# A change to a kernel

A Trainium2 kernel in raw Bass. Each change is traced through the code before it is run; then its result is given, and at the end why.

## The inputs

From the reference program:

~~~python
kernel_name = 'mk_perceiver_d1_seqx_r8_0be8db'
~~~

The reference program's inputs, by name, type and shape:

~~~text
x: float32 [1, 64, 512]
ctx_4096: float32 [1, 6272, 512]
L0_xattn_Wq: float32 [512, 4096]
L0_xattn_bq: float32 [4096]
L0_xattn_Wkv: float32 [512, 2048]
L0_xattn_bkv: float32 [2048]
L0_xattn_Wo: float32 [4096, 512]
L0_xattn_bo: float32 [512]
L0_attn_codes_attn: int32 [4, 512, 512]
L0_attn_scales_attn: float32 [4, 512, 8]
L0_attn_codes_gu: int32 [2, 1792, 512]
L0_attn_scales_gu: float32 [2, 1792, 8]
L0_attn_codes_down: int32 [512, 1792]
L0_attn_scales_down: float32 [512, 28]
L0_attn_lora_A_h: float32 [6, 16, 512]
L0_attn_lora_A_down: float32 [16, 1792]
L0_attn_lora_B_attn: float32 [4, 512, 16]
L0_attn_lora_B_gu: float32 [2, 1792, 16]
L0_attn_lora_B_down: float32 [512, 16]
L0_ffn_W_base: float32 [512, 512]
L0_ffn_b_base: float32 [512]
L0_ffn_enc0: float32 [32, 512]
L0_ffn_enc1: float32 [8, 512]
L0_ffn_coefs0: float32 [3, 512, 32]
L0_ffn_coefs1: float32 [3, 512, 8]
L0_ffn_mask0: bool [3, 512, 32]
L0_ffn_mask1: bool [3, 512, 8]
~~~

## The kernel

This version passes the check below. Parts that the changes do not touch are left out, as marked.

~~~python
from contextlib import ExitStack
import numpy as np
import concourse.bass as bass
from concourse import mybir
ALU = mybir.AluOpType
ACT = mybir.ActivationFunctionType
AX_X = mybir.AxisListType.X
F32 = mybir.dt.float32
F32R = mybir.dt.float32r
I32 = mybir.dt.int32
U16 = mybir.dt.uint16
U8 = mybir.dt.uint8
BF16 = mybir.dt.bfloat16
P = 128
HID = 512
KT = HID // P
TOK = 64
KEYS = 6272
D = 128
NKV = 8
G = 4
NH = NKV * G
ROWS = G * TOK
RT = ROWS // P
CT = 7
CHUNK = CT * P
NCH = KEYS // CHUNK
HALF = CHUNK // 2
SCALE = float(1.0 / np.sqrt(D))
FFN = 1792
FT = FFN // P
RANK = 16
R0, R1, NEXP = 32, 8, 3
RR = R0 + R1
QBLK = 64
NF4 = [-1.0, -0.6961928009986877, -0.5250730514526367, -0.39491748809814453, -0.28444138169288635,
       -0.18477343022823334, -0.09105003625154495, 0.0, 0.07958029955625534, 0.16093020141124725,
       0.24611230194568634, 0.33791524171829224, 0.44070982933044434, 0.5626170039176941,
       0.7229568362236023, 1.0]
TW = 512
def lines_above():
    return [(NF4[p + 1] - NF4[p], NF4[p] - (NF4[p + 1] - NF4[p]) * p) for p in (8, 10, 12, 14)]
def lines_below():
    slopes = [NF4[p] - NF4[p + 1] for p in (0, 2, 4)] + [(NF4[5] - NF4[7]) / 2.0]
    return [(a, -NF4[p] - a * p) for a, p in zip(slopes, (0, 2, 4, 6))]
LINES = lines_above() + lines_below()
ATT_TILES = 4 * KT
GU_COLS = 2 * FFN // TW
GU_TILES = KT * GU_COLS
NT = ATT_TILES + GU_TILES + FT
EXTRA = NT - NCH * NKV
PIECE = CHUNK // 4
PIECES = KT * (CHUNK // PIECE)
PT_TILES = 4
PLACES = 5
FIRST_WQ_PIECE = 5
def ctx_piece(s, pair, place):
    if s > 0:
        piece = PLACES * pair + place
    elif pair == 0:
        piece = (0, 1, PIECES, 2, 3)[place]
    else:
        piece = PLACES * pair + place - 1
    return piece if piece < PIECES and s < NCH - 1 else None
EPS = 1e-5
HIGHEST = 3.0e38
def split_matmuls(nc, out, hi, lo, rhi, rlo, start=True, stop=True):
    nc.tensor.matmul(out, hi, rhi, start=start, stop=False)
    nc.tensor.matmul(out, hi, rlo, start=False, stop=False)
    return nc.tensor.matmul(out, lo, rhi, start=False, stop=stop)
def wait_apart(eng, sem, value, passed):
    eng.wait_ge(sem, value)
    eng.sem_inc(passed, 1)
def perceiver_block(nc, x, ctx_t, wq, bq, wkv, bk, bv, wo, bo, codes, scales, lora_a, lora_a_down, lora_b,
                    lora_b_down, w_base, b_base, enc, coefs, mask, fourier, ident_in, out):
    with ExitStack() as top:
        def sem(name):
            return top.enter_context(nc.semaphore(name))
        where = {}
        def sb(stack, name, shape, dt):
            handle = stack.enter_context(nc.sbuf_tensor(name, shape, dt))
            where[name] = nc.sbuf_base - 4 * int(np.prod(shape[1:]))
            return handle
        def psum(stack, name, shape):
            return stack.enter_context(nc.psum_tensor(name, shape, F32))
        weights = nc.dram_tensor("expanded_weights", [NT - EXTRA, P, TW], F32).ap()
        ident = sb(top, "ident", [P, P], F32)
        acc = sb(top, "acc", [P, NKV, RT, D], F32)
        denom = sb(top, "denom", [P, NKV, RT], F32)
        mins = sb(top, "mins", [P, NKV, RT, 4], F32)
        bv_sb = sb(top, "bv_sb", [P, NKV], F32)
        phase1 = ExitStack()
        wkv_hi = sb(phase1, "wkv_hi", [P, KT, 2 * NKV * D], F32R)
        wkv_lo = sb(phase1, "wkv_lo", [P, KT, 2 * NKV * D], F32R)
        q_hi = sb(phase1, "q_hi", [P, NKV, ROWS], F32R)
        q_lo = sb(phase1, "q_lo", [P, NKV, ROWS], F32R)
        bk_sb = sb(phase1, "bk_sb", [P, NKV], F32)
        even_hi = sb(phase1, "ctx_even_hi", [P, KT, CHUNK], F32R)
        even_lo = sb(phase1, "ctx_even_lo", [P, KT, CHUNK], F32R)
        whole(nc, ctx_t, x, wq, bq, wkv, bk, bv, codes, scales, weights, wo, bo, lora_a, lora_a_down, lora_b, lora_b_down,
              w_base, b_base, enc, coefs, mask, fourier, ident_in, out, ident, acc, denom, mins, bk_sb, bv_sb, wkv_hi,
              wkv_lo, q_hi, q_lo, even_hi, even_lo, where, sem, sb, psum)
        phase1.close()
def whole(nc, ctx_t, x, wq, bq, wkv, bk, bv, codes, scales, weights, wo, bo, lora_a, lora_a_down, lora_b, lora_b_down,
          w_base, b_base, enc, coefs, mask, fourier, ident_in, out, ident, acc, denom, mins, bk_sb, bv_sb, wkv_hi,
          wkv_lo, q_hi, q_lo, even_hi, even_lo, where, sem, sb, psum):
    with ExitStack() as st:
        ctx_st = sb(st, "ctx_st", [P, PIECE], F32)
        ctx_hi = [even_hi, sb(st, "ctx_odd_hi", [P, KT, CHUNK], F32R)]
        ctx_lo = [even_lo, sb(st, "ctx_odd_lo", [P, KT, CHUNK], F32R)]
        v_hi = sb(st, "v_hi", [P, CT, 2 * D], F32R)
# ... lines 112 to 119 left out
        o_t = sb(st, "o_t", [P, ROWS], F32)
# ... lines 121 to 138 left out
        pt_psum, pt_rounded, pt_split = sem("pt_psum"), sem("pt_rounded"), sem("pt_split")
        o_psum, o_out, ot_psum, ot_added = sem("o_psum"), sem("o_out"), sem("ot_psum"), sem("ot_added")
        code_in, scale_in = sem("code_in"), sem("scale_in")
        code_narrow, offsets_ready = sem("code_narrow"), sem("offsets_ready")
# ... lines 143 to 146 left out
        NB = NCH * NKV
        ACT_LINES = ((2, 2), (5, 5), (1, 1), (4, 4))
        SPLIT_TILE = 4
        def value_tiles(i):
            if i in (0, NB - 2):
                return range(CT)
            if i in (1, NB - 1):
                return range(0)
            return range(SPLIT_TILE) if i % 2 == 0 else range(SPLIT_TILE, CT)
# ... lines 156 to 166 left out
        def v_use(s, h, t):
            return kv_number["v", (NKV * s + h) // 2, t]
        def k_use(s, h, c):
            return kv_number["k", NKV * s + h, c]
        LAST_KV = v_use(NCH - 1, NKV - 2, CT - 1)
        def v_bank(i, t):
            if i == NB - 2 and t >= SPLIT_TILE:
                return 1 - t % 2
            return t % 2
        LATE_QUERY = 6
        def query_place(h):
            return p_o[:, 0:TW // 2] if h < LATE_QUERY else p_ot[:, 0:TW // 2]
        def k_place(h, c):
            return p_s[:, 0, 0:HALF] if c == 0 else p_kv[:, h % 2, 0:HALF]
        def s_place(h, c, r):
            return p_s[:, r, 0:HALF] if c == 0 else p_kv[:, r if h % 2 == 0 else 1 - r, 0:HALF]
        RING_ODD = 6
        WB = RING_ODD + 4 * (NKV // 2)
        WO_SLOTS = NH // 2
        SLOTS = (NH + NT - EXTRA) // 2 + KT // 2
        ITEMS = SLOTS + KT // 2
        GU_FIRST = ATT_TILES
        GU_PAIRS = GU_COLS // 2
        GU_STEPS = GU_PAIRS + 1
        LAST = GU_COLS - 1
        UPPER = slice(TOK, 2 * TOK)
        LOWER = slice(0, TOK)
        FOUR = range(WO_SLOTS + 3 * KT // 2, WO_SLOTS + 3 * KT // 2 + KT // 2)
        AHEAD = ((0, 3), (3, 6), (6, 9), (9, 12), (12, 14), (14, 16), (16, 18), (18, 22))
        SUMMED = range(WO_SLOTS, WO_SLOTS + 3 * KT // 2)
        LAST_I = NB - 1
        def over(name, shape, place, skip=0):
            return nc.alloc_sbuf_tensor_at(name, shape, F32, offset=where[place] + skip)
        wkv_raw = over("wkv_raw", [P, KT, 2 * NKV * D], "wkv_lo")
        ctx_raw = over("ctx_raw", [P, KT, CHUNK], "ctx_even_lo")
# ... lines 202 to 217 left out
        ring_lo = over("ring_lo", [P, KT, 2 * NKV * D], "wkv_lo")
        def place_in_turn(place, tensors):
            got, skip = [], 0
            for name, shape in tensors:
                got.append(over(name, shape, place, skip))
                skip += -(-4 * int(np.prod(shape[1:])) // 32) * 32
            return got
# ... lines 225 to 245 left out
        WO_BANK, TURN_BANK, RANK_BANK, QKV_BANK, DOWN_BANK = 2, 3, 4, 5, 7
        GU_BANKS = (5, 6, 2)
# ... lines 248 to 254 left out
        q_psum, q_out, q_turned, q_biased = sem("q_psum"), sem("q_out"), sem("q_turned"), sem("q_biased")
# ... lines 256 to 263 left out
        HALF_COLS = [slice(i * TW // 2, (i + 1) * TW // 2) for i in range(2)]
        HALVES = (LOWER, UPPER)
# ... lines 266 to 275 left out
        def tile_quarters(n):
            m = n % WB
            if m < RING_ODD:
                return ring_odd[:, m].rearrange("p t (b c) -> p (t b) c", b=2)
            pair, which = divmod(m - RING_ODD, 4)
            slab = ring_hi if which % 2 == 0 else ring_lo
            first = (which // 2 * NKV + 2 * pair) * D
            return slab[:, :, first:first + 2 * D]
        def last_use(m):
            if m < RING_ODD:
                return v_use(NCH - 2, NKV - 2, CT - 1)
            pair, which = divmod(m - RING_ODD, 4)
            if which < 2:
                return k_use(NCH - 1, 2 * pair, 1)
            return v_use(NCH - 1, 2 * pair, CT - 1)
        def tile_of(n, j):
            return tile_quarters(n)[:, 2 * j:2 * j + 2]
        def as_quarters(bank):
            return bank.rearrange("p (b c) -> p b c", b=2)
        def tile_number(n, j):
            tile = 2 * n - NH - (KT if n > FOUR[-1] else 0)
            pair, k = divmod((tile - GU_FIRST) // 2, KT)
            if tile >= GU_FIRST and pair < GU_PAIRS:
                return GU_FIRST + 2 * KT * pair + KT * j + k
            return tile + j
        def tile_source(n, j):
# ... lines 302 to 308 left out
        SECOND_KEY = NKV
        def wkv_piece(slab, w):
            if w == 0 or w == SECOND_KEY:
                return slab[:, :, (w // NKV) * D:(w // NKV + 1) * D]
            first = (w % 2 * NKV + w // 2 * 2) * D
            return slab[:, :, first:first + 2 * D]
        def wkv_turn(w):
            return 2 if w == SECOND_KEY else w if w < 2 else w + 1
        FIRST_PARTS = ((0, 0, 1), (0, 1, 1), (1, 0, 2), (2, 0, 1), (2, 1, 1), (3, 0, 1), (3, 1, 1))
        FIRST_DONE = ((1, 2), (3, 3), (4, 5), (6, 7))
        def place_of(k):
            return 2 * (k % 2) + k // 2
        TURNS = ("z", "a", "y", "z2")
        def step(name):
            if name not in names:
                names[name] = sem(name)
            return names[name]
        block = st.enter_context(nc.Block())
        @block.sync
        def _(sp):
            def load_ctx(s, piece, first=False):
                if not first:
                    sp.wait_ge(ctx_split, PIECES * (s - 1) + piece)
                k, q = piece // 4, piece % 4
                sp.dma_start(ctx_st[:], ctx_t[s, k, :, q * PIECE:(q + 1) * PIECE]).then_inc(ctx_in, 16)
            def codes_of(n, first=False):
                if not first:
                    sp.wait_ge(code_narrow, n)
                sp.dma_start(code[:], codes[n]).then_inc(code_in, 16)
            def scales_of(n, first=False):
                if not first:
                    sp.wait_ge(scaled, n)
                for b in range(2):
                    sp.dma_start(scale[b * QBLK:(b + 1) * QBLK, :],
                                 scales[n, b].partition_broadcast(QBLK)).then_inc(scale_in, 16)
# ... lines 344 to 354 left out
            def tile_out(n):
                sp.wait_ge(scaled, n + 1)
                sp.dma_start(weights[n], slots[:, 3, :]).then_inc(weight_out, 16)
            def move_probs(i):
                if i > 0:
                    sp.wait_ge(pt_psum, 4 * i)
                for r in range(RT):
                    sp.wait_ge(exp_ready, 2 * i + 1 + r)
                    sp.dma_start(probs_r[:, r].bitcast(F32), probs[:, r]).then_inc(probs_moved, 16)
            def ring_slots(h):
                first, end = AHEAD[h]
                sp.wait_ge(kv_psum, max(last_use(m) for m in range(first, end)) + 1)
                for n in range(first, end):
                    load_slot(n)
            def load_wq(h):
                if h >= 2:
                    sp.wait_ge(q_psum, h - 1)
                sp.dma_start(wq_sb[h % 2][:], wq[:, :, h * TW:(h + 1) * TW]).then_inc(wq_in[h % 2], 16)
            def load_wkv(w):
                sp.dma_start(wkv_piece(wkv_raw, w), wkv_piece(wkv, w)).then_inc(wkv_in[w], 16)
# ... lines 375 to 387 left out
            def chunk(s, last):
                for pair in range(NKV // 2):
                    n = NKV * s + 2 * pair
                    start = n == 0
                    def load(place):
                        piece = ctx_piece(s, pair, place)
                        if piece is not None:
                            load_ctx(s + 1, piece, start and piece == 0)
                    end = last and pair == NKV // 2 - 1
                    if start:
                        load_wq(3)
# ... lines 399 to 427 left out
                    if last:
                        ring_slots(2 * pair)
                    if last and pair == 0:
                        for dst, src in ((co, coefs), (mk, mask)):
                            sp.dma_start(dst[:], src).then_inc(coef_in, 16)
# ... lines 433 to 436 left out
                    if end:
                        ring_slots(2 * pair + 1)
                        for dst, src in rows:
                            sp.dma_start(dst, src).then_inc(rows_in, 16)
# ... lines 441 to 451 left out
                    if last and not end:
                        ring_slots(2 * pair + 1)
            chunk(0, False)
            for s in range(1, NCH - 1):
# ... lines 456 to 469 left out
        def _(pool):
            def split_ctx(s, piece, half):
                n, k = PIECES * (s - 1) + piece, piece // 4
                keys = slice(piece % 4 * PIECE, (piece % 4 + 1) * PIECE)
                wait_apart(pool, ctx_rounded, n + 1, pool_passed)
                nc.gpsimd.tensor_tensor(ctx_lo[half][:, k, keys], ctx_st[:], ctx_hi[half][:, k, keys].bitcast(F32),
                                        ALU.subtract).then_inc(ctx_split, 1)
            def narrow(n, first=False):
                wait_apart(pool, code_in, 16 * (n + 1), pool_passed)
                if not first:
                    wait_apart(pool, act_lines, 4 * n, pool_passed)
                    wait_apart(pool, pool_lines, 4 * n, pool_passed)
                nc.gpsimd.tensor_copy(code16[:], code[:]).then_inc(code_narrow, 1)
            def line(j, slot):
                nc.gpsimd.tensor_scalar(slots[:, slot, :], code16[:], LINES[j][0], LINES[j][1], ALU.mult,
                                        ALU.add).then_inc(pool_lines, 1)
# ... lines 486 to 493 left out
            def last_lines(n):
                wait_apart(pool, merged, 6 * n + 2, pool_passed)
                line(7, 1)
                line(6, 3)
            def join(n):
# ... lines 499 to 505 left out
                if n == NB:
                    wait_apart(pool, w_used, WO_SLOTS + len(FOUR), pool_passed)
                place = slots[:, 3, :] if n < NB else extra[:, n - NB, :]
                nc.gpsimd.tensor_tensor(place, slots[:, 0, :], scale[:], ALU.mult).then_inc(scaled, 1)
            def sum_coefs():
                wait_apart(pool, coef_in, 32, pool_passed)
# ... lines 512 to 537 left out
            def chunk(s, par, last):
                for pair in range(NKV // 2):
                    n = NKV * s + 2 * pair
                    def split(place):
                        piece = ctx_piece(s, pair, place)
                        if piece is not None:
                            split_ctx(s + 1, piece, 1 - par)
                    if s == 0 and pair == 2:
                        wait_apart(pool, q_split, NKV, pool_passed)
                        nc.gpsimd.memset(acc[:, NKV // 2:NKV], 0.0).then_inc(cleared, 1)
                    if last and pair == 1:
                        sum_coefs()
                    end = last and pair == NKV // 2 - 1
                    last_lines(n)
                    narrow(n + 1)
                    split(0)
                    add_rowsum(n, 2 * pair)
                    split(1)
                    join(n)
# ... lines 557 to 560 left out
                    split(3)
                    add_rowsum(n + 1, 2 * pair + 1)
                    if end:
                        wait_apart(pool, kv_psum, LAST_KV + 1, pool_passed)
# ... lines 565 to 592 left out
        def _(pe):
            def project_keys(place, half, h, c, k):
                cols = slice(h * D, (h + 1) * D)
                keys = slice(c * HALF, (c + 1) * HALF)
                m = split_matmuls(nc, place, wkv_hi[:, k, cols], wkv_lo[:, k, cols],
                                  ctx_hi[half][:, k, keys], ctx_lo[half][:, k, keys],
                                  start=(k == 0), stop=(k == KT - 1))
                if k == KT - 1:
                    m.then_inc(kv_psum, 1)
            def turn_output(i):
                pe.wait_ge(o_out, i + 1)
                if i == 0:
                    pe.wait_ge(q_biased, NKV)
                else:
                    pe.wait_ge(ot_added, i)
                for r in range(RT):
                    m = nc.tensor.transpose(p_ot[:, r * D:(r + 1) * D], o_t[:, r * P:(r + 1) * P], ident[:])
                m.then_inc(ot_psum, 1)
            def turn_probs(i, c):
                if i < NB - 1:
                    pe.wait_ge(probs_moved, 32 * (i + 1))
                else:
                    pe.wait_ge(exp_ready, 2 * i + 2)
                if 4 * i + c >= 2:
                    pe.wait_ge(pt_split, 4 * i + c - 1)
                for t in range(2 * c, min(2 * c + 2, CT)):
                    for r in range(RT):
                        col = (t % 2) * ROWS + r * P
                        keys = slice(t * P, (t + 1) * P)
                        if i < NB - 1:
                            m = nc.tensor.transpose(p_t[:, c % 2, col:col + P].bitcast(F32R), probs_r[:, r, keys], ident_r[:])
                        else:
                            m = nc.tensor.transpose(p_t[:, c % 2, col:col + P], probs[:, r, keys], ident[:])
                m.then_inc(pt_psum, 1)
            def query_product(h):
                pe.wait_ge(wq_in[h % 2], 16 * (h // 2 + 1))
                if h >= LATE_QUERY:
                    pe.wait_ge(q_biased, h)
                elif h >= 1:
                    pe.wait_ge(q_out, h)
                for k in range(KT):
                    for i in range(2):
                        m = nc.tensor.matmul(query_place(h)[HALVES[i], :], xt[:, k], wq_sb[h % 2][:, k, HALF_COLS[i]],
                                             start=(k == 0), stop=(k == KT - 1))
                m.then_inc(q_psum, 1)
            def query_turn(h):
                pe.wait_ge(q_out, h + 1)
                if h >= 1:
                    pe.wait_ge(q_biased, h)
                for k in range(2):
                    m = nc.tensor.transpose(p_ot[:, ROWS + k * P:ROWS + (k + 1) * P], q_part[:, k * D:(k + 1) * D], ident[:])
                m.then_inc(q_turned, 1)
# ... lines 645 to 655 left out
            def value_tile(i, h, half, t):
                use = kv_number["v", i // 2, t]
                pe.wait_ge(scores_out, 4 * i + 4)
                pe.wait_ge(kv_split, use - 1)
                pair = h // 2 * 2
                cols = slice((NKV + pair) * D, (NKV + pair + 2) * D)
                for k in range(KT):
                    keys = slice(t * P, (t + 1) * P)
                    m = split_matmuls(nc, p_kv[:, v_bank(i, t), 0:2 * D], ctx_hi[half][:, k, keys],
                                      ctx_lo[half][:, k, keys], wkv_hi[:, k, cols], wkv_lo[:, k, cols],
                                      start=(k == 0), stop=(k == KT - 1))
                m.then_inc(kv_psum, 1)
            def weigh_values(i, first, last):
                if first == 0 and i > 0:
                    pe.wait_ge(o_out, i)
                pe.wait_ge(pt_split, 4 * i + (2 if last <= PT_TILES else 4))
                pe.wait_ge(kv_split, kv_number["v", i // 2, last - 1] + 1)
                d = slice((i % 2) * D, (i % 2 + 1) * D)
                for t in range(first, last):
                    m = split_matmuls(nc, p_o[:, 0:ROWS], v_hi[:, t, d], v_lo[:, t, d], pt_hi[:, t % PT_TILES],
                                      pt_lo[:, t % PT_TILES], start=(t == 0), stop=(t == CT - 1))
                if last == CT:
                    m.then_inc(o_psum, 1)
            used = [0]
            def next_slot():
                n = used[0]
                used[0] += 1
                pe.wait_ge(w_in[n % WB], 32 * (n // WB + 1))
                return n
# ... lines 685 to 691 left out
            def stream_apart(bank, lhs, first):
                n = next_slot()
                for j in range(2):
                    m = nc.tensor.matmul(as_quarters(bank[HALVES[j], :]), lhs, tile_of(n, j), start=first, stop=False)
                m.then_inc(w_used, 1)
            def turn(src, dst):
                for k in range(2):
                    m = nc.tensor.transpose(dst[:, k * P:(k + 1) * P], src[:, k * P:(k + 1) * P], ident[:])
                m.then_inc(step("turned"), 1)
            def mean_and_turn(n, src):
                pe.wait_ge(step("rows"), n + 1)
                nc.tensor.matmul(pb[RANK_BANK][:, 2 * P:2 * P + TOK], row_sums[:, n:n + 1].broadcast_to([P, P]),
                                 two_idents[:], start=True, stop=True).then_inc(step("mean_psum"), 1)
                turn(src, pb[TURN_BANK])
            def swap_moments(n):
                pe.wait_ge(step("moments"), n + 1)
                for i in range(2):
                    m = nc.tensor.matmul(pb[TURN_BANK][HALVES[i], 3 * P:3 * P + 6], ident[:, HALVES[1 - i]],
                                         stats[:, n, 0], start=True, stop=True)
                m.then_inc(step("swapped"), 1)
            def into_rank(dst, lhs, rhs, name):
                for k in range(len(lhs)):
                    m = nc.tensor.matmul(dst, lhs[k], rhs[k], start=(k == 0), stop=(k == len(lhs) - 1))
                m.then_inc(step(name), 1)
# ... lines 716 to 721 left out
                    m = nc.tensor.transpose(pb[h % 2][:, r * P:(r + 1) * P], acc[:, h, r, :], ident[:])
                m.then_inc(attn_turned, 1)
            def add_low_rank(bank, lhs, rhs):
                for i in range(2):
                    m = nc.tensor.matmul(bank[HALVES[i], 0:TW // 2], lhs, rhs[:, HALF_COLS[i]], start=False, stop=True)
                return m
            def project_out(h, half=None):
                pe.wait_ge(attn_t, h + 1)
                for g in range(0, G, 2) if half is None else (2 * half,):
                    stream(wo_psum, [ot[:, h, (g + j) * TOK:(g + j + 1) * TOK] for j in range(2)], h + g == 0,
                           h == NKV - 1 and g == G - 2)
            def next_keys(i, h, half, c):
                nh, nhalf = (h + 1, half) if h + 1 < NKV else (0, 1 - half)
                if c == 0:
                    pe.wait_ge(scores_out, 4 * i + 1)
                else:
                    pe.wait_ge(scores_out, 4 * i + 4)
                    pe.wait_ge(kv_split, kv_number["k", i, 1] - 1)
                for k in range(KT):
                    project_keys(k_place(h, c), nhalf, nh, c, k)
            def first_block(h, half):
                scores(0, h)
                query_product(1)
                pe.wait_ge(wkv_split, wkv_turn(1) + 1)
                for t in value_tiles(0):
                    if t == 0:
                        query_turn(1)
                    if t == 2:
                        query_product(2)
                    if t == 4:
                        query_turn(2)
                    if t == 5:
                        query_product(3)
                    value_tile(0, h, half, t)
                query_turn(3)
                query_product(4)
                pe.wait_ge(wkv_split, wkv_turn(SECOND_KEY) + 1)
                next_keys(0, h, half, 0)
                query_turn(4)
                query_product(5)
                next_keys(0, h, half, 1)
            def block_work(s, h, half):
                i = NKV * s + h
                scores(i, h)
                if i == 1:
                    query_turn(5)
                    pe.wait_ge(ident_r_in, 16)
                if i == 2:
                    query_product(7)
                turn_probs(i - 1, 0)
                turn_probs(i - 1, 1)
                if s == 0 and h + 1 < NKV:
                    pe.wait_ge(wkv_split, wkv_turn((h + 1) // 2 * 2) + 1)
                if h + 1 == NKV:
                    pe.wait_ge(ctx_split, PIECES * (s + 1))
                next_keys(i, h, half, 0)
                if i == 2:
                    query_turn(7)
                weigh_values(i - 1, 0, SPLIT_TILE)
                turn_probs(i - 1, 2)
                turn_probs(i - 1, 3)
                if i > 2:
                    turn_output(i - 2)
                if s == 0 and h % 2 == 0:
                    pe.wait_ge(wkv_split, wkv_turn(h + 1) + 1)
                for t in value_tiles(i)[:SPLIT_TILE]:
                    value_tile(i, h, half, t)
                if i == 2:
                    turn_output(0)
                next_keys(i, h, half, 1)
                if i == 1:
                    query_product(6)
                weigh_values(i - 1, SPLIT_TILE, CT)
                if i == 1:
                    query_turn(6)
                for t in value_tiles(i)[SPLIT_TILE:]:
                    value_tile(i, h, half, t)
            def last_block():
                i = NB - 1
                scores(i, NKV - 1)
                turn_probs(i - 1, 0)
                turn_probs(i - 1, 1)
                turn_output(i - 2)
                pe.wait_ge(scores_out, 4 * NB)
                turn_attention(0)
                turn_attention(1)
                project_out(0)
                weigh_values(i - 1, 0, SPLIT_TILE)
                turn_probs(i - 1, 2)
                turn_probs(i - 1, 3)
                project_out(1)
                weigh_values(i - 1, SPLIT_TILE, CT)
                turn_attention(2)
                turn_probs(i, 0)
                turn_attention(3)
                project_out(2)
                turn_output(i - 1)
                turn_probs(i, 1)
                turn_attention(4)
                project_out(3)
                weigh_values(i, 0, SPLIT_TILE)
                turn_probs(i, 2)
                turn_probs(i, 3)
                project_out(4)
            pe.wait_ge(cleared, 1)
            for _ in range(8):
                nc.tensor.matmul(p_t[:, 0, 0:2 * P], acc[:, 0, 0, :], acc[:, 0, :, :].rearrange("p r d -> p (r d)"),
                                 start=True, stop=True)
            pe.wait_ge(wkv_split, 1)
            for k in range(KT):
                for c in range(2):
                    pe.wait_ge(first_split, FIRST_DONE[k][c])
                    project_keys(k_place(NKV - 1, c), 0, 0, c, k)
                if k == 0:
                    pe.wait_ge(ident_in_sb, 16)
                    pe.wait_ge(xhat_ready, 1)
                    for kx in range(KT):
                        t = nc.tensor.transpose(p_ot[:, kx * TOK:(kx + 1) * TOK], xhat[:, kx * P:(kx + 1) * P],
                                                ident[0:TOK, 0:TOK])
                    t.then_inc(xt_psum, 1)
            pe.wait_ge(xt_ready, 1)
            query_product(0)
            query_turn(0)
            first_block(0, 0)
            for s in range(NCH):
# ... lines 847 to 860 left out
            project_out(5, 0)
            turn_output(NB - 1)
            project_out(5, 1)
            project_out(6)
# ... lines 865 to 963 left out
                if n == 3:
                    turn_gated(GU_PAIRS)
            low_down(0, FT - EXTRA)
            pe.wait_ge(step("h_t"), GU_STEPS)
            low_down(FT - EXTRA, FT).then_inc(step("low_d"), 1)
            pe.wait_ge(scaled, NT)
            for e in range(EXTRA):
                for i in range(2):
                    nc.tensor.matmul(down_psum[HALVES[i], 0:TW // 2], ht[:, FT - EXTRA + e],
                                     extra[:, e, HALF_COLS[i]], start=False, stop=False)
            pe.wait_ge(late_in, 16 * len(late))
            pe.wait_ge(step("e_d"), 1)
            add_low_rank(down_psum, e_d[:], lb_d[:]).then_inc(step("d_psum"), 1)
            mean_and_turn(1, xb)
            z2ts = [z2t[:, place_of(k)] for k in range(KT)]
            pe.wait_ge(step("copied"), TURNS.index("z2") + 1)
            for k in range(KT):
                for i in range(2):
                    m = nc.tensor.matmul(pb[RANK_BANK][i * TOK:i * TOK + RR, 0:TOK], en[:, k], z2ts[k], start=(k == 0),
                                         stop=(k == KT - 1))
            m.then_inc(step("low_f"), 1)
            swap_moments(1)
            for n in range(KT // 2):
                stream(wo_psum, z2ts[2 * n:2 * n + 2], n == 0)
            pe.wait_ge(step("e_f"), 1)
            pe.wait_ge(step("folded_out"), 1)
            for i in range(2):
                rank_rows = slice(i * TOK, i * TOK + RR)
                m = nc.tensor.matmul(wo_psum[HALVES[i], 0:TW // 2], e_f[rank_rows, :], w_four[rank_rows, :], start=False,
                                     stop=True)
            m.then_inc(step("f_psum"), 1)
        @block.scalar
        def _(act):
            def round_kv(use, dst, src, bias=None):
                act.wait_ge(kv_psum, use + 1)
                nc.scalar.activation(dst, src, ACT.Identity, bias=0.0 if bias is None else bias).then_inc(kv_rounded, 1)
            def round_keys(i, h, c):
                nh = (h + 1) % NKV
                round_kv(kv_number["k", i, c], k_hi[:, c * HALF:(c + 1) * HALF], k_place(h, c), bk_sb[:, nh:nh + 1])
            def round_values(i, t):
                round_kv(kv_number["v", i // 2, t], v_hi[:, t], p_kv[:, v_bank(i, t), 0:2 * D])
            def round_probs(i, c):
                act.wait_ge(pt_psum, 4 * i + c + 1)
                n, at = min(2, CT - 2 * c), 2 * c % PT_TILES
                nc.scalar.activation(pt_hi[:, at:at + n, :].rearrange("p t q -> p (t q)"),
                                     p_t[:, c % 2, 0:n * ROWS], ACT.Copy).then_inc(pt_rounded, 1)
            def output_out(i):
                act.wait_ge(o_psum, i + 1)
                nc.scalar.activation(o_t[:], p_o[:, 0:ROWS], ACT.Copy).then_inc(o_out, 1)
            def round_ctx(s, h, par, place):
                piece = ctx_piece(s, h // 2, place)
                if piece is None:
                    return
                if s == 0 and piece == FIRST_WQ_PIECE:
                    act.wait_ge(q_split, NKV)
                act.wait_ge(ctx_in, 16 * (PIECES * s + piece + 1))
                keys = slice(piece % 4 * PIECE, (piece % 4 + 1) * PIECE)
                nc.scalar.activation(ctx_hi[1 - par][:, piece // 4, keys], ctx_st[:], ACT.Copy).then_inc(ctx_rounded, 1)
            def lines(n, first=0, last=4):
                act.wait_ge(code_narrow, n + 1)
                for k, (j, slot) in enumerate(ACT_LINES[first:last], first):
                    if n >= 1:
                        if k < 3:
                            act.wait_ge(merged, 6 * (n - 1) + 3 + k)
                        else:
                            act.wait_ge(joined, n)
                    nc.scalar.activation(slots[:, slot, :], code16[:], ACT.Identity, bias=offsets[:, k:k + 1],
                                         scale=LINES[j][0]).then_inc(act_lines, 1)
            def load_table(function, place):
                nc.scalar.activation(spare[:, place:place + 1], ident[:, 0:1], function)
            def root(n):
                act.wait_ge(step("variance"), n + 1)
                nc.scalar.activation(mv[:, n, 3:4], mv[:, n, 2:3], ACT.Sqrt).then_inc(step("deviation"), 1)
            def divide(h):
                act.wait_ge(inverted, h + 1)
                act.wait_ge(ot_added, (NCH - 1) * NKV + h + 1)
                for r in range(RT):
                    m = nc.scalar.activation(acc[:, h, r, :], acc[:, h, r, :], ACT.Copy, scale=denom[:, h, r:r + 1])
                m.then_inc(divided, 1)
            def query_out(h):
                act.wait_ge(q_psum, h + 1)
                if h >= 1:
                    act.wait_ge(q_turned, h)
                nc.scalar.activation(q_part[:], query_place(h), ACT.Copy).then_inc(q_out, 1)
            def round_first(k, c, n):
                act.wait_ge(first_in[k], 16)
                keys = slice(c * HALF, (c + n) * HALF)
                nc.scalar.activation(even_hi[:, k, keys], ctx_raw[:, k, keys], ACT.Copy).then_inc(first_rounded, 1)
            def round_wkv(w):
                act.wait_ge(wkv_in[w], 16)
                nc.scalar.activation(wkv_piece(wkv_hi, w), wkv_piece(wkv_raw, w), ACT.Copy).then_inc(wkv_rounded, 1)
            def weigh(i, h, half, r):
                now = 0 if half else 3
                if r == 0:
                    act.wait_ge(max_ready, i + 1)
                    nc.scalar.activation(alpha[:, h % 4, :], drop, ACT.Exp).then_inc(alpha_ready, 1)
                nc.scalar.activation(probs[:, r, :], probs[:, r, :], ACT.Exp, bias=mins[:, h, r, now:now + 1],
                                     scale=-1.0, accum_out=rowsum[:, h % 4, r:r + 1]).then_inc(exp_ready, 1)
            def first_block():
                query_out(1)
                weigh(0, 0, 0, 0)
                round_values(0, 0)
                weigh(0, 0, 0, 1)
                for t in range(1, CT):
                    if t in (2, 5):
                        query_out(2 if t == 2 else 3)
                    round_values(0, t)
                    if t == 2:
                        round_ctx(0, 0, 0, 0)
                    if t == 3:
                        round_wkv(SECOND_KEY)
                    if t == 4:
                        round_wkv(2)
                query_out(4)
                round_keys(0, 0, 0)
                query_out(5)
                round_ctx(0, 0, 0, 1)
                round_keys(0, 0, 1)
                lines(1)
            def block_work(s, h, half, last):
                i = NKV * s + h
                if i >= 2:
                    output_out(i - 2)
                round_probs(i - 1, 0)
                round_probs(i - 1, 1)
                if i == 2:
                    query_out(7)
                weigh(i, h, half, 0)
                weigh(i, h, half, 1)
                round_keys(i, h, 0)
                if h % 2 == 0:
                    round_ctx(s, h, half, 0)
                round_probs(i - 1, 2)
                round_probs(i - 1, 3)
                if i == 1:
                    round_wkv(3)
                if h % 2 == 1:
                    round_ctx(s, h, half, 3)
                for n, t in enumerate(value_tiles(i)[:SPLIT_TILE]):
                    round_values(i, t)
                    if n == 1 and i < NKV - 2:
                        round_wkv(h + 2)
                    elif n == 1:
                        lines(i + 1, 0, 1)
                    if n == 2:
                        lines(i + 1, 0 if i < NKV - 2 else 1, 2)
                    if h % 2 == 0 and n == 2:
                        round_ctx(s, h, half, 1)
                if i == 1:
                    lines(i + 1, 0, 2)
                round_keys(i, h, 1)
                if i == 1:
                    query_out(6)
                for t in value_tiles(i)[SPLIT_TILE:]:
                    round_values(i, t)
                round_ctx(s, h, half, 2 if h % 2 == 0 else 4)
                if last and h >= 2:
                    divide(h - 2)
                lines(i + 1, 2, 4)
            def last_block():
                i = NB - 1
                output_out(i - 2)
                round_probs(i - 1, 0)
                round_probs(i - 1, 1)
                weigh(i, NKV - 1, 0, 0)
                weigh(i, NKV - 1, 0, 1)
                round_probs(i - 1, 2)
                round_probs(i - 1, 3)
                divide(NKV - 3)
                output_out(i - 1)
                for c in range(2):
                    round_probs(i, c)
                divide(NKV - 2)
                for c in range(2, 4):
                    round_probs(i, c)
            act.dma_start(wkv_piece(wkv_raw, 0), wkv_piece(wkv, 0)).then_inc(wkv_in[0], 16)
            for k in (1, 3):
                act.dma_start(ctx_raw[:, k], ctx_t[0, k]).then_inc(first_in[k], 16)
            act.dma_start(wkv_piece(wkv_raw, SECOND_KEY), wkv_piece(wkv, SECOND_KEY)).then_inc(wkv_in[SECOND_KEY], 16)
            round_wkv(0)
            act.wait_ge(var_ready, 1)
            nc.scalar.activation(mv0[:, 3:4], mv0[:, 2:3], ACT.Sqrt).then_inc(std_ready, 1)
            for k, c, n in FIRST_PARTS:
                round_first(k, c, n)
            act.wait_ge(offsets_ready, 1)
            nc.scalar.activation(alpha[:, 3, 0:1], offsets[:, 0:1], ACT.Exp)
            act.wait_ge(vecs_in, 48)
            for c in range(2):
                round_keys(-1, NKV - 1, c)
            round_wkv(1)
            query_out(0)
            lines(0)
            first_block()
# ... lines 1157 to 1165 left out
            root(0)
            act.wait_ge(w_used, WO_SLOTS + len(FOUR))
            nc.scalar.activation(w_four[:], pb[DOWN_BANK][:, 0:TW // 2], ACT.Copy, scale=0.5).then_inc(step("folded_out"), 1)
            load_table(ACT.Exp, 1)
            lines(NB + 1)
            for c in range(GU_STEPS):
                w = 2 * P if c < GU_PAIRS else P
                act.wait_ge(step("gu_psum"), c + 1)
                if c >= 2:
                    act.wait_ge(step("one_plus"), c - 1)
                nc.scalar.activation(gate[:, c % 2, 0, 0:w], pb[GU_BANKS[c % 3]][:, 0:w], ACT.Exp,
                                     scale=-1.0).then_inc(step("exp_gate"), 1)
            load_table(ACT.Sqrt, 2)
            root(1)
            act.wait_ge(step("final"), 1)
            act.dma_start(out[:, HALF_COLS[1]], res[UPPER, :]).then_inc(step("stored"), 16)
        @block.vector
        def _(dve):
# ... lines 1184 to 1190 left out
            def split_keys(i, h, c):
                nh, keys = (h + 1) % NKV, slice(c * HALF, (c + 1) * HALF)
                split_kv(kv_number["k", i, c], k_lo[:, keys], k_place(h, c), k_hi[:, keys], bk_sb[:, nh:nh + 1])
            def split_values(i, t):
                split_kv(kv_number["v", i // 2, t], v_lo[:, t], p_kv[:, v_bank(i, t), 0:2 * D], v_hi[:, t])
            def split_probs(i, c):
                dve.wait_ge(pt_rounded, 4 * i + c + 1)
                n, at = min(2, CT - 2 * c), 2 * c % PT_TILES
                nc.vector.tensor_tensor(pt_lo[:, at:at + n, :].rearrange("p t q -> p (t q)"),
                                        p_t[:, c % 2, 0:n * ROWS],
                                        pt_hi[:, at:at + n, :].rearrange("p t q -> p (t q)").bitcast(F32),
                                        ALU.subtract).then_inc(pt_split, 1)
            def add_output(i, h):
                dve.wait_ge(alpha_ready, i + 1)
                dve.wait_ge(ot_psum, i + 1)
                par = h % 4
                for r in range(RT):
                    m = nc.vector.scalar_tensor_tensor(acc[:, h, r, :], acc[:, h, r, :], alpha[:, par, r:r + 1],
                                                       p_ot[:, r * D:(r + 1) * D], ALU.mult, ALU.add)
                m.then_inc(ot_added, 1)
# ... lines 1211 to 1226 left out
            def larger(slot, other):
                nc.vector.tensor_tensor(slots[:, slot, :], slots[:, slot, :], slots[:, other, :], ALU.max).then_inc(merged, 1)
            def larger_or_zero(slot, other):
                nc.vector.scalar_tensor_tensor(slots[:, slot, :], slots[:, slot, :], 0.0, slots[:, other, :], ALU.max,
                                               ALU.max).then_inc(merged, 1)
            def merge(n, k):
                if k == 0:
                    dve.wait_ge(pool_lines, 4 * n + 1)
                    dve.wait_ge(act_lines, 4 * n + 3)
                    larger_or_zero(0, 1)
                elif k == 1:
                    dve.wait_ge(pool_lines, 4 * n + 2)
                    larger(2, 3)
                elif k == 2:
                    dve.wait_ge(merged, 6 * n + 2)
                    larger(0, 2)
                elif k == 3:
                    dve.wait_ge(act_lines, 4 * n + 4)
                    larger_or_zero(4, 5)
                elif k == 4:
                    dve.wait_ge(pool_lines, 4 * n + 4)
                    larger(3, 1)
                else:
                    dve.wait_ge(merged, 6 * n + 5)
                    larger(4, 3)
            def invert(h):
                dve.wait_ge(denom_summed, (NCH - 1) * NKV + h + 1)
                nc.vector.reciprocal(denom[:, h, :], denom[:, h, :]).then_inc(inverted, 1)
            def attention_t(h):
                dve.wait_ge(attn_turned, h + 1)
                nc.vector.tensor_scalar(ot[:, h, :], pb[h % 2][:, 0:ROWS], bv_sb[:, h:h + 1], None,
                                        ALU.add).then_inc(attn_t, 1)
            pairs = KT // 2
            def sum_quarters(n):
                return qkv_sum[:, 2 * n:2 * n + 2].rearrange("p t (b c) -> p (t b) c", b=2)
# ... lines 1262 to 1273 left out
            def sum_rows(n, dst, bank, other):
                nc.vector.scalar_tensor_tensor(dst[:], bank[:, 0:TW // 2], 1.0, other[:], ALU.mult, ALU.add,
                                               accum_out=row_sums[:, n:n + 1]).then_inc(step("rows"), 1)
# ... lines 1277 to 1294 left out
            def inverse(n):
                dve.wait_ge(step("deviation"), n + 1)
                nc.vector.reciprocal(mv[:, n, 2:3], mv[:, n, 3:4]).then_inc(step("inverse"), 1)
            def turned(name, dst, bank):
                dve.wait_ge(step("turned"), TURNS.index(name) + 1)
                nc.vector.tensor_copy(dst[:], bank[:, 0:KT * TOK].rearrange("p (k t) -> p k t", k=KT)).then_inc(
                    step("copied"), 1)
            def finish_query(h):
                dve.wait_ge(q_turned, h + 1)
                if h >= 1:
                    dve.wait_ge(q_split, h)
                for i in range(2):
                    m = nc.vector.tensor_tensor(q_f[:, i * P:(i + 1) * P].rearrange("p (k t) -> p k t", k=2),
                                                p_ot[:, ROWS:2 * ROWS].rearrange("p (k i t) -> p k i t", k=2, i=2)[:, :, i],
                                                bq_sb[:, G * h + 2 * i:G * h + 2 * i + 2].unsqueeze(2).broadcast_to(
                                                    [P, 2, TOK]), ALU.add)
                m.then_inc(q_biased, 1)
                dve.wait_ge(q_biased, h + 1)
                nc.vector.tensor_copy(q_hi[:, h], q_f[:]).then_inc(q_rounded, 1)
                dve.wait_ge(q_rounded, h + 1)
                nc.vector.tensor_tensor(q_lo[:, h], q_f[:], q_hi[:, h].bitcast(F32), ALU.subtract).then_inc(q_split, 1)
            def split_first(part, k, c, n):
                dve.wait_ge(first_rounded, part + 1)
                keys = slice(c * HALF, (c + n) * HALF)
                nc.vector.tensor_tensor(even_lo[:, k, keys], ctx_raw[:, k, keys], even_hi[:, k, keys].bitcast(F32),
                                        ALU.subtract).then_inc(first_split, 1)
            def split_wkv(w):
                dve.wait_ge(wkv_rounded, wkv_turn(w) + 1)
                nc.vector.tensor_tensor(wkv_piece(wkv_lo, w), wkv_piece(wkv_raw, w), wkv_piece(wkv_hi, w).bitcast(F32),
                                        ALU.subtract).then_inc(wkv_split, 1)
            def first_block():
                score_stats(0, 0, 0)
                for t in range(CT):
                    split_values(0, t)
                    if t < 6:
                        merge(0, t)
                    if t in (1, 3, 6):
                        finish_query({1: 1, 3: 2, 6: 3}[t])
                    if t == 3:
                        split_wkv(SECOND_KEY)
                    if t == 4:
                        split_wkv(2)
                split_keys(0, 0, 0)
                finish_query(4)
                split_keys(0, 0, 1)
            def block_work(s, h, half, last):
                i = NKV * s + h
                score_stats(i, h, half)
                split_probs(i - 1, 0)
                split_probs(i - 1, 1)
                merge(i, 0)
                if i == 1:
                    finish_query(5)
                merge(i, 1)
                split_keys(i, h, 0)
                merge(i, 2)
                if i == 2:
                    finish_query(7)
                split_probs(i - 1, 2)
                split_probs(i - 1, 3)
                if i == 1:
                    split_wkv(3)
                if i == 6:
                    dve.wait_ge(cleared, 2)
                if i > 2:
                    add_output(i - 2, (h - 2) % NKV)
                if last and h >= 2:
                    invert(h - 2)
                tiles = value_tiles(i)[:SPLIT_TILE]
                for n in range(3):
                    if n < len(tiles):
                        split_values(i, tiles[n])
                    merge(i, 3 + n)
                if 1 < i < NKV - 2:
                    split_wkv(h + 2)
                for t in tiles[3:]:
                    split_values(i, t)
                split_keys(i, h, 1)
                if i == 1:
                    finish_query(6)
                if i == 2:
                    add_output(0, 0)
                for t in value_tiles(i)[SPLIT_TILE:]:
                    split_values(i, t)
            def last_block():
                i = NB - 1
                score_stats(i, NKV - 1, 0)
                split_probs(i - 1, 0)
                split_probs(i - 1, 1)
                attention_t(0)
                attention_t(1)
                add_output(i - 2, NKV - 3)
                invert(NKV - 3)
                merge(i, 0)
                merge(i, 1)
                split_probs(i - 1, 2)
                split_probs(i - 1, 3)
                merge(i, 2)
                merge(i, 3)
                attention_t(2)
                split_probs(i, 0)
                attention_t(3)
                add_output(i - 1, NKV - 2)
                invert(NKV - 2)
                split_probs(i, 1)
                attention_t(4)
                merge(i, 4)
                split_probs(i, 2)
                split_probs(i, 3)
                merge(i, 5)
            dve.wait_ge(x_in, 16)
            nc.vector.bn_stats(stats0[:], x_in_sb[:]).then_inc(ln_step, 1)
            dve.wait_ge(ln_step, 1)
            nc.vector.bn_aggr(mv0[:, 0:2], stats0[:]).then_inc(ln_step, 1)
            dve.wait_ge(ln_step, 2)
            nc.vector.tensor_scalar(mv0[:, 2:3], mv0[:, 1:2], EPS, None, ALU.add).then_inc(var_ready, 1)
            split_wkv(0)
            dve.wait_ge(std_ready, 1)
            nc.vector.reciprocal(mv0[:, 2:3], mv0[:, 3:4]).then_inc(ln_step, 1)
            dve.wait_ge(ln_step, 3)
            nc.vector.tensor_scalar(xhat[:], x_in_sb[:], mv0[:, 0:1], mv0[:, 2:3], ALU.subtract,
                                    ALU.mult).then_inc(xhat_ready, 1)
            for part, (k, c, n) in enumerate(FIRST_PARTS):
                split_first(part, k, c, n)
                if part == 2:
                    dve.wait_ge(xt_psum, 1)
                    nc.vector.tensor_copy(xt[:], p_ot[:, 0:KT * TOK].rearrange("p (k t) -> p k t", k=KT)).then_inc(
                        xt_ready, 1)
            dve.wait_ge(vecs_in, 48)
            for c in range(2):
                split_keys(-1, NKV - 1, c)
            finish_query(0)
            split_wkv(1)
            dve.wait_ge(cleared, 1)
# ... lines 1429 to 1535 left out
def kernel(**inputs):
# ... lines 1537 to 1541 left out
    def k_tiles(m):
        return m.reshape(-1, P, m.shape[1]).transpose(1, 0, 2)
    def weight_tiles(m):
        o, i = m.shape
        return m.T.reshape(i // P, P, o // TW, TW).transpose(0, 2, 1, 3).reshape(-1, P, TW)
    def scale_tiles(m):
        o, b = m.shape
        return m.T.reshape(b // 2, 2, o // TW, TW).transpose(0, 2, 1, 3).reshape(-1, 2, TW)
    def all_tiles(f, att, gate_up, down):
        both = gate_up.reshape(2, GU_COLS, TW // 2, -1).transpose(1, 0, 2, 3).reshape(GU_COLS, TW, -1)
        return _np.concatenate([f(m) for m in att] + [f(m) for m in both] + [f(down)])
# ... lines 1553 to 1586 left out
    for name, m in laid.items():
        m = _np.ascontiguousarray(m)
        arrays[f"in_{name}"] = m
        args.append(nc.dram_tensor(f"in_{name}", m.shape, _mybir.dt.from_np(m.dtype), kind="ExternalInput").ap())
    args.append(nc.dram_tensor("out_x", (TOK, HID), _mybir.dt.float32, kind="ExternalOutput").ap())
# ... lines 1592 to 1595 left out
~~~

## The check

Each version is built for the chip and then run in the instruction-level simulator with its race detector on. The run must end, and the outputs must be finite and agree with the reference within bounds. A version can fail by a data race, a semaphore race, a deadlock, NaN or inf, wrong values, a read of memory that it has not written, or a refusal by the build. The simulator fills memory that was never written with NaN and refuses most reads of bytes that still belong to an earlier tile.

## Change 1, to the kernel above

~~~diff
--- before.py
+++ after.py
@@ -57,10 +57,10 @@
 def ctx_piece(s, pair, place):
     if s > 0:
         piece = PLACES * pair + place
-    elif pair == 0:
-        piece = (0, 1, PIECES, 2, 3)[place]
+    elif pair < 2:
+        piece = ((0, 1, PIECES, 2, 3), (4, PIECES, 5, 6, 7))[pair][place]
     else:
-        piece = PLACES * pair + place - 1
+        piece = PLACES * pair + place - 2
     return piece if piece < PIECES and s < NCH - 1 else None
 EPS = 1e-5
 HIGHEST = 3.0e38
@@ -767,7 +767,7 @@
                     query_turn(5)
                     pe.wait_ge(ident_r_in, 16)
                 if i == 2:
-                    query_product(7)
+                    query_turn(6)
                 turn_probs(i - 1, 0)
                 turn_probs(i - 1, 1)
                 if s == 0 and h + 1 < NKV:
@@ -776,7 +776,7 @@
                     pe.wait_ge(ctx_split, PIECES * (s + 1))
                 next_keys(i, h, half, 0)
                 if i == 2:
-                    query_turn(7)
+                    query_product(7)
                 weigh_values(i - 1, 0, SPLIT_TILE)
                 turn_probs(i - 1, 2)
                 turn_probs(i - 1, 3)
@@ -787,13 +787,13 @@
                 for t in value_tiles(i)[:SPLIT_TILE]:
                     value_tile(i, h, half, t)
                 if i == 2:
-                    turn_output(0)
+                    query_turn(7)
                 next_keys(i, h, half, 1)
                 if i == 1:
                     query_product(6)
                 weigh_values(i - 1, SPLIT_TILE, CT)
-                if i == 1:
-                    query_turn(6)
+                if i == 2:
+                    turn_output(0)
                 for t in value_tiles(i)[SPLIT_TILE:]:
                     value_tile(i, h, half, t)
             def last_block():
@@ -1009,6 +1009,8 @@
                                      p_t[:, c % 2, 0:n * ROWS], ACT.Copy).then_inc(pt_rounded, 1)
             def output_out(i):
                 act.wait_ge(o_psum, i + 1)
+                if i == 1:
+                    act.wait_ge(ot_psum, i)
                 nc.scalar.activation(o_t[:], p_o[:, 0:ROWS], ACT.Copy).then_inc(o_out, 1)
             def round_ctx(s, h, par, place):
                 piece = ctx_piece(s, h // 2, place)
@@ -1086,13 +1088,13 @@
                     output_out(i - 2)
                 round_probs(i - 1, 0)
                 round_probs(i - 1, 1)
-                if i == 2:
-                    query_out(7)
                 weigh(i, h, half, 0)
                 weigh(i, h, half, 1)
                 round_keys(i, h, 0)
                 if h % 2 == 0:
                     round_ctx(s, h, half, 0)
+                if i == 2:
+                    query_out(7)
                 round_probs(i - 1, 2)
                 round_probs(i - 1, 3)
                 if i == 1:
@@ -1349,7 +1351,7 @@
                 split_keys(i, h, 0)
                 merge(i, 2)
                 if i == 2:
-                    finish_query(7)
+                    finish_query(6)
                 split_probs(i - 1, 2)
                 split_probs(i - 1, 3)
                 if i == 1:
@@ -1370,9 +1372,8 @@
                 for t in tiles[3:]:
                     split_values(i, t)
                 split_keys(i, h, 1)
-                if i == 1:
-                    finish_query(6)
                 if i == 2:
+                    finish_query(7)
                     add_output(0, 0)
                 for t in value_tiles(i)[SPLIT_TILE:]:
                     split_values(i, t)
~~~

### Trace

1. Hunks in order.
   - `ctx_piece`: for s=0 the place-to-piece map changes. It touches `ctx_st`, odd `ctx_hi`/`ctx_lo`, `ctx_in`, `ctx_rounded`, `ctx_split`.
   - PE: `query_turn(6)` moves from the end of block 1 to after `scores(2)`. `query_product(7)` goes after `next_keys(2,0)`, `query_turn(7)` after the value tiles, `turn_output(0)` after `weigh_values(1, 4, 7)`.
   - Scalar: `output_out(1)` gains a wait on `ot_psum` 1, and `query_out(7)` moves behind `round_keys(2,0)` and the place-0 piece.
   - Vector: `finish_query(6)` moves to block 2 after `merge(2,2)`, `finish_query(7)` to after `split_keys(2,1)`.

2. Piece cover, PIECES=16. Pair 0 gives 0,1,-,2,3; pair 1 gives 4,-,5,6,7; pair 2 gives 8..12; pair 3 gives 13,14,15, then 16 and 17, which become None. All 16 occur once, ascending, so `ctx_in` 16*(piece+1) and `ctx_rounded` n+1 match their order.

3. Does piece 15, now at pair 3 place 2, arrive before `pe.wait_ge(ctx_split, 16)` in block 7? Scalar rounds place 2 at the end of block 6, before `lines(7,2,4)`. Its load waits for `ctx_split` 15, given by `split(1)`. The pool's `split(2)` falls in lines 557-560, not printed; they lie between `join(n)` and `split(3)`. A cycle would need it behind something that waits for keys of block 7. Even `last_lines(7)` needs only `merged` 44, which is `merge(7,1)`, ahead of `split_keys(7,0)`. No cycle appears in the printed lines.

4. Is piece 5 still guarded? It is now rounded at the end of block 2 under `act.wait_ge(q_split, NKV)`. The eighth `q_split` is `finish_query(7)`, after `split_keys(2,1)`. Scalar has already issued `round_keys(2,1)`, so the vector queue reaches it. Its `q_turned` 8 comes from PE before `next_keys(2,1)`. The wait is met, and the pool's split of piece 5 follows through `ctx_rounded`.

5. Piece 4 is now rounded before `query_out(7)`, so it loses the implied `q_psum` 8. Does a query operand lie in piece 4? `FIRST_WQ_PIECE = 5` puts the query weights from piece 5 on. The placement of `xt` and other small operands is in omitted lines and cannot be settled here.

6. Query 6 by hand. Product 6 at block 1 waits `q_biased` 6 and writes `p_ot[:, 0:256]`; `query_out(6)` raises `q_out` to 7. `query_turn(6)` waits `q_out` 7 and `q_biased` 6, writes columns 256:512 and raises `q_turned` to 7. Vector reads that half in `finish_query(6)` and brings `q_biased` to 7.

7. Query 7. `query_product(7)` waits `q_biased` 7 through `h >= LATE_QUERY`, so the vector read of bank `p_ot` is over. `query_out(7)` waits `q_psum` 8 and `q_turned` 7, so `q_part` is free. `query_turn(7)` waits `q_out` 8, so the scalar read is over before PE writes the bank. `turn_output(0)` waits `q_biased` 8. Every pair on this bank is ordered.

8. Does block 2 lock? PE at product 7 waits for `finish_query(6)`, behind `split_keys(2,0)`, behind `round_keys(2,0)`, behind `next_keys(2,0)`, which PE issued earlier. `merge(2,0..2)` need lines of tile 2, of which scalar's own are issued at block 1. Scalar at `query_out(7)` waits only for that product. `split_probs(1,0)` and `(1,1)` precede `finish_query(6)`. The chain drains.

9. Later in block 2, `turn_output(0)` waits `finish_query(7)`, which needs `split_keys(2,1)`; PE has already issued `next_keys(2,1)`. Vector then waits `ot_psum` 1 in `add_output(0,0)`. This closes.

10. `o_t` reuse: `weigh_values(1,4,7)` now precedes `turn_output(0)`, so `o_psum` 2 no longer implies that transpose has read `o_t`. The added `act.wait_ge(ot_psum, i)` with i=1 covers exactly that. For block 3 onward `turn_output(i-2)` still precedes the final weigh, and matmuls complete in program order, as the Trainium skill's TensorE page states.

11. `q_f` is reused under `q_split` h. `q_hi[:, 6]` and `[:, 7]` are finished in block 2, well before blocks 6 and 7 use them; the waits in `scores` are not printed. `alpha` slot 0 is next rewritten at block 4. `turn_output(1)` waits `ot_added` 1 before overwriting `p_ot`.

12. Sync: the load at pair 1 place 3 waits for `ctx_split` 6, so for piece 5 and `q_split` 8. Block 2's query chain needs no `move_probs(2)`, only probabilities of block 1, so an early load position does not close a loop.

13. Weighing: no fault is found. The riskiest access is the overwrite of `o_t` by `output_out(1)`, closed by `act.wait_ge(ot_psum, i)`. The residue is the omitted overlay map near piece 4. The forecast is a pass.

Verdict before the run: it passes the check (chance of passing: 80 in 100).

### Result

The version passed the check. It also gave the right result on a Trainium2 chip.

## Why change 1 passed

A near version failed with a data race:

~~~text
RaceCondition: Single-core race (core 0)
WRITE(o_t) without proper synchronization with prior op READ(o_t) which is PE instruction #427, but this WRITE is only synchronized with PE instructions through #426.
Prior Instruction I-4066 :  PE Matmult wait:S[q_biased]>=8 out=[dt.float32@p_ot_set:[[512, 128], [1, 128]]] in=[dt.float32@ident_set:[[128, 128], [1, 128]], dt.float32@o_t_set:[[256, 128], [1, 128]]] start_tensor_calc=True stop_tensor_calc=True is_transpose=True tile_size=(128, 128) tile_position=(0, 0) 
[cut]
~~~

From that version to this one:

~~~diff
--- before.py
+++ after.py
@@ -1010,4 +1010,6 @@
             def output_out(i):
                 act.wait_ge(o_psum, i + 1)
+                if i == 1:
+                    act.wait_ge(ot_psum, i)
                 nc.scalar.activation(o_t[:], p_o[:, 0:ROWS], ACT.Copy).then_inc(o_out, 1)
             def round_ctx(s, h, par, place):
~~~

The riskiest place is the reuse of `o_t`. `turn_output(0)` reads it, and `output_out(1)` overwrites it. In the kernel before the change, PE issued `turn_output(0)` ahead of `weigh_values(i - 1, SPLIT_TILE, CT)` in block 2. `o_psum` 2 therefore came after that read, because matmuls complete in program order by the Trainium skill's TensorE page. The change puts `turn_output(0)` behind that product, so `act.wait_ge(o_psum, i + 1)` no longer covers the transpose. The added `act.wait_ge(ot_psum, i)` with i=1 does, since `m.then_inc(ot_psum, 1)` sits on the last transpose.

The near version differs only in that wait. Its message names the WRITE of `o_t` against a PE transpose that waits for `q_biased` >= 8, which is `turn_output(0)`. The write was synchronized only through #426, while the read is #427. The deciding rule comes from the code and the message: a semaphore covers only PE work up to the instruction that raises it. From block 3 on, `turn_output(i - 2)` again precedes the product that raises `o_psum`.

The new wait cannot lock. `output_out(1)` stands in block 3, and `turn_output(0)` needs only `o_out` 1 and `q_biased` 8, both supplied by block 2 work.

The trace in hindsight. The forecast was right. Step 10 decided it: it saw that `o_psum` 2 stopped covering the read of `o_t` and named the added wait that does.

Step 8 is false where it says scalar at `query_out(7)` "waits only for that product": `act.wait_ge(q_turned, h)` also asks for `q_turned` 7, which step 7 itself lists. `query_turn(6)` supplies it earlier, so the finding stands.

Steps 3 and 12 leaned on left-out pool and sync lines for the order of splits and loads. Step 5 left open the overlay near piece 4, and step 11 the waits in `scores`. The pass in the simulator settles those doubts for the check; the chip run gave the right result but does not by itself prove every order.

To carry over. When a read of a shared buffer is moved behind the instruction whose semaphore releases that buffer's next writer, check that the writer also waits on a semaphore that covers the moved read, for each trip where the order differs.
